# A change to a kernel

A Trainium2 kernel in raw Bass for eight cores. Each change is traced through the code before it is run; then its result is given, and at the end why.

## The inputs

From the reference program:

~~~python
kernel_name = 'mk_seq_postln_d1_jaxref_1024_cd1a77'
~~~

The reference program's inputs, by name, type and shape, before any split over the cores:

~~~text
L0_attn_x: float32 [16, 2048, 1024]
L0_attn_w_qkv: float32 [1024, 3072]
L0_attn_w_out: float32 [2048, 1024]
L0_attn_alpha: float32 [16]
L0_attn_beta: float32 [16]
L0_ffn_w_gate: int32 [3072, 1024]
L0_ffn_w_up: int32 [3072, 1024]
L0_ffn_w_down: int32 [1024, 3072]
~~~

## The kernel

This version passes the check below. Parts that the changes do not touch are left out, as marked.

~~~python
import numpy as np
import ml_dtypes
from contextlib import ExitStack
import concourse.bass as bass
import concourse.mybir as mybir
from concourse.bass_utils import run_bass_kernel_spmd
F32 = mybir.dt.float32
BF16 = mybir.dt.bfloat16
I32 = mybir.dt.int32
AF = mybir.ActivationFunctionType
OP = mybir.AluOpType
NCORE = 8
SEQ = 2
T = 2048
DM = 1024
NH = 16
ST = 512
NST = T // ST
NCH = ST // 128
NJ = DM // 128
NU = 3072 // 128
NCK = NU // 2
NPR = NJ // 2
NSG = SEQ * NST
NR = 14
NR0 = 8
NHELD = 3
W_STEPS = 2 * NJ
N_STEPS = NU
NSTEP = NSG * W_STEPS + (NSG - 1) * N_STEPS
S127_2 = float(np.float32(1.0) / (np.float32(127.0) * np.float32(127.0)))
INV_EPS = 1.0e6
CV = {
# ... lines 34 to 40 left out
PE_PRO = ("k0 q0 v0 k1 den0.0 den0.1 q1 v1 tx0 tx1 tx2 tx3 k2 hk0 den1.0 den1.1 "
# ... lines 42 to 45 left out
PE_CY = ("k0 w0 v0 w1 q0 n0.0 den0.0 n0.1 den0.1 k1 n1.0 n1.1 v1 q1 "
# ... lines 47 to 49 left out
ACT_PRO = ("ek0 eq0 ek1 rc0.0 rc0.1 eq1 ex0 ex1 ex2 ex3 ek2 rc1.0 rc1.1 xk0 "
# ... lines 51 to 55 left out
ACT_CY = ("ek0 sqa0 eq0 sqa1 rc0.0 rc0.1 ek1 sqb0 eq1 sqb1 "
# ... lines 57 to 59 left out
DVE_PRO = ("kphi0 sk0.0 sk0.1 qphi0 dr0.0 dr0.1 kv0 sv0.0 sv0.1 stc0 nu0.0 "
# ... lines 61 to 73 left out
DVE_CY = ("kphi0 sk0.0 sk0.1 z0.0 z0.1 z0.2 z0.3 kv0 sv0.0 sv0.1 z1.0 z1.1 "
# ... lines 75 to 82 left out
PE_END = ("w0 w1 n0.0 n0.1 n1.0 n1.1 g0 g1 g2 g3 g4 g5 g6 g7 g8 g9 g10 g11 "
          "g12 g13 g14 g15 g16 g17 g18 g19 g20 g21 g22 g23 f0 f1 f2 f3")
ACT_END = ("sqa0 sqa1 s0 s1 sqb0 s2 sqb1 s3 s4 s5 s6 s7 s8 s9 s10 s11 s12 s13 "
           "s14 s15 s16 s17 s18 s19 s20 s21 s22 s23 fsq0 fsq1 fsq2 fsq3")
DVE_END = ("z0.0 z0.1 z0.2 z0.3 z1.0 z1.1 nma0 z1.2 z1.3 nma1 y0 y1 r0.0 r0.1 "
# ... lines 88 to 91 left out
FROM_NEXT = ("k", "v", "q", "den", "ek", "eq", "rc", "kphi", "sk", "kv", "sv",
             "qphi", "dr", "stc", "nu", "of", "wp", "tx",
             "ex")
HELD = ("hk", "hv", "hq", "xk", "xv", "xq")
W_PARTS = {"wa": range(0, 4), "wb": range(4, 6), "wc": range(6, NJ)}
FROM_LAST = ("n", "r", "nmb", "sqb", "o")
# ... lines 98 to 112 left out
def w_step(sg, h2, j):
    return (0 if sg == 0 else W_STEPS + 40 * (sg - 1)) + h2 * NJ + j
def n_step(sg, h2, m):
    return W_STEPS + 40 * sg + (W_STEPS if sg + 1 < NSG else 0) + h2 * NCK + m
def ring_source(n):
    if n < W_STEPS:
        return "w", 0, n // NJ, n % NJ
    sg, r = divmod(n - W_STEPS, 40)
    if sg + 1 < NSG:
        if r < W_STEPS:
            return "w", sg + 1, r // NJ, r % NJ
        r -= W_STEPS
    return "n", sg, r // NCK, r % NCK
def g_last(m):
    return 0
def u_last(m):
    return 0
def d_last(i):
    return 1 if i % 3 == 2 else 0
def gu_cast(kind, M):
    last = g_last if kind == "g" else u_last
    return M // NCK <= last(M % NCK)
def gu_stored(kind, M):
    last = g_last if kind == "g" else u_last
    return M // NCK == last(M % NCK)
def is_cast(n):
    kind, sg, h2, i = ring_source(n)
    return sg == 0 if kind == "w" else sg <= d_last(h2 * NCK + i)
def is_stored(n):
    kind, sg, h2, i = ring_source(n)
    return sg == (0 if kind == "w" else d_last(h2 * NCK + i))
def ring_slot(n):
    return n % NR0 if n < W_STEPS else (n - W_STEPS) % NR
def ring_last(n):
    if n < W_STEPS + NR0:
        return n - NR0
    return n - NR if n >= W_STEPS + NR else -1
def ring_next(n):
    return n + NR0 if n < W_STEPS else n + NR
def ring_loads(n):
    return 16 * sum(is_cast(k) == is_cast(n) and ring_slot(k) == ring_slot(n)
                    for k in range(n + 1))
def held(idx):
    return NPR <= idx < NPR + NHELD
def held_no(t, a):
    return 3 * a + "kvq".index(t)
def live(idx):
    return idx - min(max(idx - NPR, 0), NHELD)
def gu_loads(kind, M):
    return 16 * sum(gu_cast(kind, k) == gu_cast(kind, M)
                    for k in range(M % 3, M + 1, 3))
def gu_stores(kind, M):
    return 16 * sum(gu_stored(kind, k) for k in range(M % 3, M + 1, 3))
def ring_stores(n):
    return 16 * sum(is_stored(k) and ring_slot(k) == ring_slot(n)
                    for k in range(n + 1))
def build_nc():
    nc = bass.Bass("TRN2", target_bir_lowering=False,
                   dynamic_dma_scratch_size=8192)
    x_in = nc.dram_tensor("x", [SEQ, T, DM], F32, kind="ExternalInput").ap()
    wq_in = nc.dram_tensor("wq", [12, 128, 2048], F32,
                           kind="ExternalInput").ap()
    wo_in = nc.dram_tensor("wo", [W_STEPS, 128, 1024], F32,
                           kind="ExternalInput").ap()
    wg_in = nc.dram_tensor("wg", [NCK, 128, 2048], I32,
                           kind="ExternalInput").ap()
    wu_in = nc.dram_tensor("wu", [NCK, 128, 2048], I32,
                           kind="ExternalInput").ap()
    wd_in = nc.dram_tensor("wd", [N_STEPS, 128, 1024], I32,
                           kind="ExternalInput").ap()
    ab_in = nc.dram_tensor("ab", [1, 2 * NH], F32, kind="ExternalInput").ap()
    cv_in = nc.dram_tensor("cv", [128, 8], F32, kind="ExternalInput").ap()
    ident_in = nc.dram_tensor("ident", [128, 128], BF16,
                              kind="ExternalInput").ap()
    bones_in = nc.dram_tensor("bones", [128, 128], BF16,
                              kind="ExternalInput").ap()
    ones1_in = nc.dram_tensor("ones1", [1, 128], F32, kind="ExternalInput").ap()
    out_d = nc.dram_tensor("out", [SEQ, T, DM], F32, kind="ExternalOutput").ap()
    wq_s = nc.dram_tensor("wq_s", [12, 128, 2048], BF16, kind="Internal").ap()
    wg_s = nc.dram_tensor("wg_s", [NCK, 128, 2048], BF16, kind="Internal").ap()
    wu_s = nc.dram_tensor("wu_s", [NCK, 128, 2048], BF16, kind="Internal").ap()
    wo_s = nc.dram_tensor("wo_s", [W_STEPS, 128, 1024], BF16,
                          kind="Internal").ap()
    wd_s = nc.dram_tensor("wd_s", [N_STEPS, 128, 1024], BF16,
# ... lines 197 to 199 left out
    def sb(name, cols, dt, parts=128):
        return e(nc.sbuf_tensor(name, [parts, cols], dt))
# ... lines 202 to 210 left out
    wq_buf = sb("wq_buf", 3 * 2048, BF16)
    wg_buf = sb("wg_buf", 3 * 2048, BF16)
    wu_buf = sb("wu_buf", 3 * 2048, BF16)
    ring = sb("ring", NR * 1024, BF16)
    xT = sb("xT", NJ * ST, BF16)
    work = sb("work", NCH * DM, F32)
# ... lines 217 to 226 left out
    sgb = [sb(f"sgb{i}", ST, BF16) for i in range(4)]
    hbuf = sb("hbuf", NU * ST, BF16)
    junk = sb("junk", DM, BF16)
    stat = sb("stat", 48, F32)
    for name, (idx, val) in CV.items():
        nc.const_aps.register(F32, val, cv_sb[:, idx:idx + 1])
    A_ps = e(nc.psum_tensor("A_ps", [128, 1024], F32))
    B_ps = e(nc.psum_tensor("B_ps", [128, 1024], F32))
    C_ps = e(nc.psum_tensor("C_ps", [128, 1024], F32))
    D_ps = e(nc.psum_tensor("D_ps", [128, 1024], F32))
    def bank(c):
        return (C_ps, D_ps)[c // 2][:, (c % 2) * 512:(c % 2) * 512 + 512]
    def w_bank(sg, h2, c):
        if sg == NSG - 1 and h2 == 1:
            return f_bank(c // 2, c % 2)
        return bank(c)
    def n_bank(sg, h2, c):
        return w_bank(sg + 1, h2, c)
    def f_bank(c, h2):
        return (A_ps, B_ps, C_ps, D_ps)[c][:, h2 * 512:h2 * 512 + 512]
    def f_tile(i):
        if i < 14:
            return ring[:, i * 1024:i * 1024 + 1024]
        if i < 22:
            return runs[:, (i - 14) * 512:(i - 14) * 512 + 512].bitcast(BF16)
        return ebuf[:, (i - 22) * 512:(i - 22) * 512 + 512].bitcast(BF16)
    def ring_at(n):
        return ring[:, ring_slot(n) * 1024:ring_slot(n) * 1024 + 1024]
    def wq_home(idx, t):
        if idx == 2:
            return ring[:, NR0 * 1024 + t * 2048:NR0 * 1024 + (t + 1) * 2048]
        buf = wg_buf if idx == 0 else wu_buf if idx == 1 else wq_buf
        return buf[:, t * 2048:(t + 1) * 2048]
    def held_at(t, a):
        if a == 2:
            return wq_home(2, "kqv".index(t)).bitcast(F32)
        o = "kvq".index(t) * 2048 + a * 6144
        return hbuf[:, o:o + 2048].bitcast(F32)
    def held_bank(n):
        if n >= 6:
            return B_ps if n == 8 else A_ps
        return (C_ps, D_ps)[n % 2]
    def t_bank(c):
        return bank(c).bitcast(BF16).rearrange("p (j t) -> p j t", j=NJ)
    def t_cols(dst, c):
        return dst.ap().rearrange("p (j t) -> p j t", j=NJ)[
            :, :, c * 128:(c + 1) * 128]
    def sem(name):
        return e(nc.semaphore(name))
    s_const = sem("s_const")
    s_x0 = [sem(f"s_x0{i}") for i in range(NCH)]
    s_xbf = [sem(f"s_xbf{i}") for i in range(NSG)]
    s_xt = sem("s_xt")
    s_yt = sem("s_yt")
    s_wq = [sem(f"s_wq{i}") for i in range(3)]
    s_wg = [sem(f"s_wg{i}") for i in range(3)]
    s_wu = [sem(f"s_wu{i}") for i in range(3)]
    s_ring = [sem(f"s_ring{i}") for i in range(NR)]
    c_wq = [sem(f"c_wq{i}") for i in range(12)]
    c_wg = [sem(f"c_wg{i}") for i in range(3)]
    c_wu = [sem(f"c_wu{i}") for i in range(3)]
    c_ring = [sem(f"c_ring{i}") for i in range(NR)]
    s_out = sem("s_out")
    s_wdl = sem("s_wdl")
    s_fin = sem("s_fin")
    st_wq = [sem(f"st_wq{i}") for i in range(12)]
    st_wg = [sem(f"st_wg{i}") for i in range(3)]
    st_wu = [sem(f"st_wu{i}") for i in range(3)]
    st_ring = [sem(f"st_ring{i}") for i in range(NR)]
    p_bc = sem("p_bc")
    p_tx = sem("p_tx")
# ... lines 298 to 302 left out
    p_held = sem("p_held")
    p_ring = sem("p_ring")
    p_g = sem("p_g")
    p_u = sem("p_u")
    p_f = sem("p_f")
    a_ex = sem("a_ex")
    a_held = sem("a_held")
    a_ey = sem("a_ey")
    a_dec = sem("a_dec")
    a_k = sem("a_k")
    a_q = sem("a_q")
    a_ln = sem("a_ln")
    a_rc = sem("a_rc")
# ... lines 316 to 324 left out
    v_kv = sem("v_kv")
    v_q = sem("v_q")
    v_scan = sem("v_scan")
    v_st = sem("v_st")
    v_dr = sem("v_dr")
    v_nu = sem("v_nu")
    v_of = sem("v_of")
    v_z = sem("v_z")
    v_add = sem("v_add")
    v_nma = sem("v_nma")
    v_nmb = sem("v_nmb")
    v_y1 = sem("v_y1")
    v_h = sem("v_h")
    v_r2 = sem("v_r2")
    v_o = sem("v_o")
    def cvap(name, parts=128):
        return cv_sb[0:parts, CV[name][0]:CV[name][0] + 1]
    def ring_landed(eng, n):
        eng.wait_ge((c_ring if is_cast(n) else s_ring)[ring_slot(n)], ring_loads(n))
    def gu_landed(eng, kind, M):
        if kind == "g":
            done = c_wg if gu_cast(kind, M) else s_wg
        else:
            done = c_wu if gu_cast(kind, M) else s_wu
        eng.wait_ge(done[M % 3], gu_loads(kind, M))
    def wq_landed(eng, idx, t):
        if idx < NPR:
            eng.wait_ge(c_wq[3 * idx + t], 16)
        elif idx < 2 * NPR:
            eng.wait_ge(c_wq[9 + t], 16)
        else:
            eng.wait_ge(s_wq[t], 16 * (idx - 2 * NPR + 1))
    def wq_stored(eng, i):
        eng.wait_ge(st_wq[i], 16)
    def gu_kept(eng, kind, m):
        M = (g_last(m) if kind == "g" else u_last(m)) * NCK + m
        eng.wait_ge((st_wg if kind == "g" else st_wu)[m % 3],
                    gu_stores(kind, M))
    def ring_stored(eng, n):
        if is_stored(n):
            eng.wait_ge(st_ring[ring_slot(n)], ring_stores(n))
    def wo_kept(eng, i):
        ring_stored(eng, w_step(0, i // NJ, i % NJ))
    def wd_kept(eng, i):
        ring_stored(eng, n_step(d_last(i), i // NCK, i % NCK))
    def x_t(sg):
        return xT if sg else y1T
    def two(ap):
        return ap.rearrange("p (o t) -> p o t", o=2)
    def q_twice(a, jj):
        return qb[a % 2][:, jj * 512:(jj + 1) * 512].rearrange(
            "p (o t) -> p o t", o=1).broadcast_to([128, 2, 512])
    def ks_runs(jj):
        return runs[:, jj * 2048 + 1024:jj * 2048 + 2048]
    def kv_runs(jj):
        return runs[:, jj * 2048:jj * 2048 + 1024]
    block = e(nc.Block())
    @block.sync
    def _(s):
        for dst, src in ((cv_sb, cv_in), (bones_sb, bones_in),
                         (ident_sb, ident_in), (ones1_sb, ones1_in), (ab_sb, ab_in)):
            s.dma_start(out=dst[:], in_=src).then_inc(s_const, 16)
        def store_wq(i):
            wq_landed(s, i // 3, i % 3)
            s.dma_start(out=wq_s[i], in_=wq_home(i // 3, i % 3)).then_inc(
                st_wq[i], 16)
        def store_ring(n):
            if n < NSTEP and is_stored(n):
                kind, sg, h2, i = ring_source(n)
                ring_landed(s, n)
                s.dma_start(
                    out=wo_s[h2 * NJ + i] if kind == "w" else wd_s[h2 * NCK + i],
                    in_=ring_at(n)).then_inc(st_ring[ring_slot(n)], 16)
        def x_transpose(sg):
            s.wait_ge(s_xbf[sg], 64)
            s.wait_ge(p_q, live(4 * sg))
            for c in range(NCH):
                s.dma_start(
                    out=t_cols(xT, c),
                    in_=xy[sg % 3][:, c * DM:(c + 1) * DM].rearrange(
                        "p (j f) -> p j f", j=NJ),
                    transpose=True).then_inc(s_xt, 16)
        def y1_transpose(sg):
            for c in range(NCH):
                s.wait_ge(v_y1, sg * 4 + c + 1)
                s.wait_ge(p_u, NU * sg)
                s.dma_start(
                    out=t_cols(y1T, c),
                    in_=xy[sg % 3][:, c * DM:(c + 1) * DM].rearrange(
                        "p (j f) -> p j f", j=NJ),
                    transpose=True).then_inc(s_yt, 16)
        def load_wq(idx, t):
            i = 3 * (idx % NPR) + t
            wq_stored(s, i)
            if idx == 2 * NPR:
                wq_stored(s, 9 + t)
            s.wait_ge((p_k, p_q, p_v)[t], live(idx))
            s.dma_start(out=wq_buf[:, t * 2048:(t + 1) * 2048],
                        in_=wq_s[i]).then_inc(s_wq[t], 16)
        def load_gu(M):
            sg, m = divmod(M, NCK)
            slot = M % 3
            for kind, buf, src, used, done in (
                    ("g", wg_buf, wg_s, p_g, s_wg),
                    ("u", wu_buf, wu_s, p_u, s_wu)):
                if gu_cast(kind, M):
                    continue
                gu_kept(s, kind, m)
                if gu_stored(kind, M - 3):
                    gu_kept(s, kind, (M - 3) % NCK)
                s.wait_ge(used, 2 * (M - 2))
                s.dma_start(out=buf[:, slot * 2048:(slot + 1) * 2048],
                            in_=src[m]).then_inc(done[slot], 16)
        def store_gu(kind, M):
            if M >= NSG * NCK or not gu_stored(kind, M):
                return
            slot = M % 3
            buf, dst, st = ((wg_buf, wg_s, st_wg) if kind == "g"
                            else (wu_buf, wu_s, st_wu))
            gu_landed(s, kind, M)
            s.dma_start(out=dst[M % NCK],
                        in_=buf[:, slot * 2048:(slot + 1) * 2048]).then_inc(
                            st[slot], 16)
        def load_ring(n):
            if n >= NSTEP or is_cast(n):
                return
            kind, sg, h2, i = ring_source(n)
            i += h2 * (NJ if kind == "w" else NCK)
            if kind == "w":
                wo_kept(s, i)
            else:
                wd_kept(s, i)
            if ring_last(n) >= 0:
                s.wait_ge(p_ring, ring_last(n) + 1)
                ring_stored(s, ring_last(n))
            else:
                s.wait_ge(v_kv, NPR + NHELD)
                s.wait_ge(a_q, NPR + NHELD)
            s.dma_start(out=ring_at(n), in_=(wo_s if kind == "w" else wd_s)[i]
                        ).then_inc(s_ring[ring_slot(n)], 16)
        def load_f(i):
            if i == 0:
                s.wait_ge(p_ring, NSTEP)
            elif i == 14:
                s.wait_ge(v_of, 2 * NPR * NSG)
            elif i == 22:
                s.wait_ge(v_q, NPR * NSG)
            wd_kept(s, i)
            s.dma_start(out=f_tile(i), in_=wd_s[i]).then_inc(s_wdl, 16)
        def store_last(c):
            r0 = (NST - 1) * ST + c * 128
            s.wait_ge(v_o, 4 * (NSG - 1) + c + 1)
            s.dma_start(out=out_d[SEQ - 1, r0:r0 + 128, :],
                        in_=work[:, c * DM:(c + 1) * DM]).then_inc(s_fin, 16)
        for i in range(12):
            store_wq(i)
        for n in range(NR0):
            store_ring(n)
        for M in (0, 2, 1):
            store_gu("g", M)
        for M in (0, 2, 1):
            store_gu("u", M)
        for kind, sg, a, b in steps("", PE_C0, PE_CY, PE_END):
            if kind in ("k", "v", "q"):
                idx = sg * NPR + a
                if idx + 1 < NPR * NSG:
                    load_wq(idx + 1, "kqv".index(kind))
                if kind == "q" and a == NPR - 1 and sg + 1 < NSG:
                    x_transpose(sg + 1)
            elif kind == "hk":
                for n in range(NR0, NR0 + 4):
                    store_ring(n)
            elif kind == "hv":
                for n in range(NR0 + 4, 2 * NR0):
                    store_ring(n)
            elif kind == "w" and sg:
                for j in range(NJ):
                    store_ring(w_step(sg, a, j) + 6)
                    load_ring(ring_next(w_step(sg, a, j)))
            elif kind == "n":
                for m in range(6 * b, 6 * b + 6):
                    store_ring(n_step(sg, a, m) + 6)
                    load_ring(ring_next(n_step(sg, a, m)))
                if a == 0 and b == 0 and sg + 1 < NSG:
                    y1_transpose(sg + 1)
            elif kind == "g" and a % 2 == 1:
                m = a // 2
                if sg or m:
                    store_gu("g", sg * NCK + m + 2)
                    store_gu("u", sg * NCK + m + 2)
                if sg == 0 and m == 1:
                    for n in range(W_STEPS, W_STEPS + NR0):
                        load_ring(n)
                if sg == 0 and m == 6:
                    for n in range(W_STEPS + NR0, W_STEPS + NR):
                        load_ring(n)
                M = sg * NCK + m + 3
                if M < NSG * NCK:
                    load_gu(M)
                if sg == NSG - 1 and a < 16:
                    for i in range(3):
                        load_f(m * 3 + i)
            elif kind == "f":
                store_last(a)
        s.wait_ge(s_fin, 64)
    @block.gpsimd
    def _(g):
        def cast_x(sg):
            sq, st = divmod(sg, NST)
            if sg >= 3:
                g.wait_ge(v_r2, 8 * (sg - 2))
            for c in range(NCH):
                r0 = st * ST + c * 128
                g.dma_start(out=xy[sg % 3][:, c * DM:(c + 1) * DM],
                            in_=x_in[sq, r0:r0 + 128, :]).then_inc(
                                s_xbf[sg], 16)
        def cast_x0():
            for c in range(NCH):
                g.dma_start(out=xy[0][:, c * DM:(c + 1) * DM],
                            in_=x_in[0, c * 128:c * 128 + 128, :]).then_inc(
                                s_x0[c], 16)
        def cast_wq(i):
            g.dma_start(out=wq_home(i // 3, i % 3),
                        in_=wq_in[i]).then_inc(c_wq[i], 16)
        def cast_gu(kind, M):
            if M >= NSG * NCK or not gu_cast(kind, M):
                return
            slot = M % 3
            buf, src, used, done = ((wg_buf, wg_in, p_g, c_wg) if kind == "g"
                                    else (wu_buf, wu_in, p_u, c_wu))
            if M >= 3:
                g.wait_ge(used, 2 * (M - 2))
                if gu_stored(kind, M - 3):
                    gu_kept(g, kind, (M - 3) % NCK)
            else:
                a = 0 if kind == "g" else 1
                g.wait_ge((p_k, p_q, p_v)[M], a + 1)
                g.wait_ge(p_held, held_no("kqv"[M], a) + 1)
                wq_stored(g, 3 * a + M)
            g.dma_start(out=buf[:, slot * 2048:(slot + 1) * 2048],
                        in_=src[M % NCK]).then_inc(done[slot], 16)
        def cast_ring(n):
            if n >= NSTEP or not is_cast(n):
                return
            kind, sg, h2, i = ring_source(n)
            if ring_last(n) >= 0:
                g.wait_ge(p_ring, ring_last(n) + 1)
                ring_stored(g, ring_last(n))
            src = wo_in[h2 * NJ + i] if kind == "w" else wd_in[h2 * NCK + i]
            g.dma_start(out=ring_at(n), in_=src).then_inc(
                c_ring[ring_slot(n)], 16)
        def store_out(sg):
            sq, st = divmod(sg, NST)
            for c in range(NCH):
                r0 = st * ST + c * 128
                g.wait_ge(v_o, 4 * sg + c + 1)
                g.dma_start(out=out_d[sq, r0:r0 + 128, :],
                            in_=work[:, c * DM:(c + 1) * DM]).then_inc(
                                s_out, 16)
        cast_x0()
        for i in range(6):
            cast_wq(i)
        cast_x(1)
        for i in range(6, 12):
            cast_wq(i)
        for n in range(NR0):
            cast_ring(n)
        for M in (0, 2, 1):
            cast_gu("g", M)
        for M in (0, 2, 1):
            cast_gu("u", M)
        for n in range(NR0, NR0 + 6):
            cast_ring(n)
        for kind, sg, a, b in steps("", PE_C0, PE_CY, PE_END):
            if kind == "w":
                for j in range(6 if sg == 0 and a == 0 else 0, NJ):
                    cast_ring(ring_next(w_step(sg, a, j)))
            elif kind == "n":
                for m in range(6 * b, 6 * b + 6):
                    cast_ring(ring_next(n_step(sg, a, m)))
            elif kind == "g" and a % 2 == 1:
                M = sg * NCK + a // 2 + 3
                cast_gu("g", M)
                cast_gu("u", M)
                if sg == 0 and a == 5:
                    cast_x(2)
                if sg and a == 3:
                    store_out(sg - 1)
                    if sg + 2 < NSG:
                        cast_x(sg + 2)
        g.wait_ge(s_out, 64 * (NSG - 1))
    @block.tensor
    def _(t):
        t.wait_ge(v_dec, 1)
        t.wait_ge(s_const, 80)
        t.matmul(A_ps[:, 0:2 * NH], ones1_sb[:], dtmp_sb[:], start=True,
                 stop=True).then_inc(p_bc, 1)
        def qkv_group(sg, wts, ps):
            for sub in range(2):
                woff = sub * 1024
                for ki in range(NJ):
                    m = t.matmul(
                        ps[:, sub * 512:sub * 512 + 512],
                        wts[:, woff + ki * 128:woff + (ki + 1) * 128],
                        x_t(sg)[:, ki * ST:(ki + 1) * ST],
                        start=(ki == 0), stop=(ki == NJ - 1))
            return m
        def transposes(src, c, done):
            for j in range(NJ):
                m = t.transpose(t_bank(c)[:, j, :],
                                src[:, c * DM + j * 128:c * DM + j * 128 + 128],
                                ident_sb[:])
            m.then_inc(done, 1)
        def unit(wbuf, U, ps):
            woff = (U // 2 % 3) * 2048 + U % 2 * 1024
            for ki in range(NJ):
                m = t.matmul(
                    ps[:, U % 2 * 512:U % 2 * 512 + 512],
                    wbuf[:, woff + ki * 128:woff + (ki + 1) * 128],
                    y1T[:, ki * ST:(ki + 1) * ST],
                    start=(ki == 0), stop=(ki == NJ - 1))
            return m
        for c in range(NCH):
            t.wait_ge(s_x0[c], 16)
            transposes(xy[0], c, p_tx)
        n_kv = n_den = 0
        for kind, sg, a, b in steps(PE_PRO, PE_C0, PE_CY, PE_END):
            idx = sg * NPR + a
            if kind == "k":
                if a == 0 and sg == 0:
                    t.wait_ge(v_ex, NCH)
                elif a == 0:
                    t.wait_ge(s_xt, 64 * (sg - 1))
                if idx == 0:
                    t.wait_ge(v_dc, 1)
                elif idx == NPR + NHELD:
                    t.wait_ge(a_held, 3 * NHELD - 1)
                else:
                    t.wait_ge(a_q, idx)
                wq_landed(t, idx, 0)
                qkv_group(sg, wq_home(idx, 0), A_ps).then_inc(p_k, 1)
# ... lines 666 to 673 left out
            elif kind == "q":
                t.wait_ge(a_k, idx + 1)
                wq_landed(t, idx, 1)
                qkv_group(sg, wq_home(idx, 1), A_ps).then_inc(p_q, 1)
            elif kind in ("hk", "hv", "hq"):
# ... lines 679 to 683 left out
                elif n == 6:
                    t.wait_ge(a_q, NPR)
                elif n == 7:
                    t.wait_ge(a_held, 7)
# ... lines 688 to 693 left out
            elif kind == "den":
                t.wait_ge(v_dr, 2 * idx + b + 1)
                t.wait_ge(v_kv, n_kv)
                if n_den:
                    t.wait_ge(a_ln, n_den)
                if idx == NPR + 1 and b == 0:
                    t.wait_ge(a_held, 3 * NHELD)
                for dec in range(2):
# ... lines 702 to 707 left out
            elif kind == "tx":
                t.wait_ge(s_xbf[1], 64)
                t.wait_ge(v_ex, NCH)
                transposes(xy[1], a, p_tx)
            elif kind == "ty" and sg == 0:
                t.wait_ge(v_z, 8)
                t.wait_ge(v_y1, a + 1)
                transposes(xy[0], a, p_ty)
            elif kind in ("w", "wp") or kind in W_PARTS:
                h2, js = a, W_PARTS.get(kind, range(NJ))
                if kind == "wp":
                    h2, js = 0, range(a, b + 1)
                elif sg == 0 and a == 0:
                    js = range(6, NJ)
                for j in js:
# ... lines 723 to 726 left out
                    for dec in range(2):
                        kt = dec * NJ + j
                        for c in range(NCH):
                            if j == 0 and dec == 0:
                                if h2 == 1 and sg == NSG - 1:
                                    t.wait_ge(a_q, NPR * NSG)
                                    t.wait_ge(a_ln, 2 * NPR * NSG)
                                elif h2 == 1:
                                    t.wait_ge(v_z, 8 * sg + c + 1)
                                elif sg == 0 and c == 0:
                                    t.wait_ge(a_held, 6)
                                elif sg and c == 0:
                                    t.wait_ge(a_sil, NU * sg)
                                elif sg and c == 2:
                                    t.wait_ge(v_h, NU * sg)
                            m = t.matmul(
# ... lines 743 to 745 left out
                                ring_at(n)[:, dec * 512:dec * 512 + 512],
                                start=(j == 0 and dec == 0),
                                stop=(j == NJ - 1 and dec == 1))
                    m.then_inc(p_ring, 1)
            elif kind == "n":
                for k in range(6 * b, 6 * b + 6):
                    n = n_step(sg, a, k)
                    ring_landed(t, n)
                    for half in range(2):
                        kt = 2 * k + half
                        for c in range(NCH):
# ... lines 757 to 764 left out
                            m = t.matmul(
                                n_bank(sg, a, c),
                                hbuf[:, kt * ST + c * 128:
                                     kt * ST + (c + 1) * 128],
                                ring_at(n)[:, half * 512:half * 512 + 512],
                                start=(kt == 0), stop=(kt == NU - 1))
                    m.then_inc(p_ring, 1)
            elif kind == "g":
                U = sg * NU + a
                M = U // 2
                if a == 0 and sg == 0:
                    t.wait_ge(a_ey, NCH)
                elif a == 0:
                    t.wait_ge(s_yt, 64 * sg)
                r_done = 8 * (sg - 1) + (4 if sg + 1 < NSG else 0) + a + 1
                if a >= 2:
                    t.wait_ge(a_sil, U - 1)
                elif sg:
                    t.wait_ge(v_r2, r_done)
                gu_landed(t, "g", M)
                unit(wg_buf, U, C_ps).then_inc(p_g, 1)
                if a >= 2:
                    t.wait_ge(v_h, U - 1)
                elif sg:
                    t.wait_ge(v_r2, r_done + 2)
                gu_landed(t, "u", M)
                unit(wu_buf, U, D_ps).then_inc(p_u, 1)
            elif kind == "f":
                if a == 0:
                    t.wait_ge(s_wdl, 16 * N_STEPS)
                if a < 2:
                    t.wait_ge(v_r2, 8 * (NSG - 2) + 4 + 2 * a + 2)
                elif a == 2:
                    t.wait_ge(a_sil, NU * NSG)
                for h2 in range(2):
                    for kt in range(NU):
                        if a == 0 and h2 == 0:
                            t.wait_ge(v_h, NU * sg + kt + 1)
                        m = t.matmul(
                            f_bank(a, h2),
                            hbuf[:, kt * ST + a * 128:kt * ST + a * 128 + 128],
                            f_tile(h2 * NCK + kt // 2)[
                                :, kt % 2 * 512:kt % 2 * 512 + 512],
                            start=(kt == 0), stop=(kt == NU - 1))
                    m.then_inc(p_f, 1)
    @block.scalar
    def _(s):
# ... lines 812 to 818 left out
        for kind, sg, a, b in steps(ACT_PRO, ACT_C0, ACT_CY, ACT_END):
            idx = sg * NPR + a
            n = 2 * idx + b
            if kind == "ex":
                s.wait_ge(p_tx, NCH + a + 1)
                s.activation(t_cols(xT, a), t_bank(a), AF.Copy).then_inc(
                    a_ex, 1)
            elif kind == "ey" and sg == 0:
                s.wait_ge(p_ty, a + 1)
                s.activation(t_cols(y1T, a), t_bank(a), AF.Copy).then_inc(
# ... lines 829 to 836 left out
            elif kind == "ek":
# ... lines 838 to 847 left out
                if idx:
                    s.wait_ge(v_kv, idx)
                s.activation(kphi[:], k_from, AF.Relu).then_inc(a_k, 1)
            elif kind == "eq":
                if held(idx):
# ... lines 853 to 858 left out
                if idx > 1:
                    s.wait_ge(v_nu, 2 * (idx - 1))
                s.activation(qb[a % 2][:], q_from, AF.Relu).then_inc(a_q, 1)
            elif kind == "rc":
                s.wait_ge(p_den, n + 1)
# ... lines 864 to 911 left out
            elif kind == "s":
                U = sg * NU + a
                s.wait_ge(p_g, U + 1)
                if U >= 4:
                    s.wait_ge(v_h, U - 3)
                s.activation(sgb[U % 4][:],
                             C_ps[:, U % 2 * 512:U % 2 * 512 + 512], AF.Silu,
                             scale=cvap("inv127")).then_inc(a_sil, 1)
    @block.vector
    def _(v):
# ... lines 922 to 937 left out
        v.wait_ge(v_dc, 5)
        def scans(sg, a, jj, src, dst, kd):
            j = 2 * a + jj
            for dec in range(2):
                sidx = j * 4 + kd * 2 + dec
                v.tensor_tensor_scan(
                    dst[:, dec * 512:(dec + 1) * 512],
                    dcols_sb[:, dec * 8 + j:dec * 8 + j + 1]
                    .broadcast_to([128, 512]),
                    src[:, jj * 512:(jj + 1) * 512],
                    0.0 if sg % NST == 0 else states_sb[:, sidx:sidx + 1],
                    OP.mult, OP.add).then_inc(v_scan, 1)
        n_add = 0
        for kind, sg, a, b in steps(DVE_PRO, DVE_C0, DVE_CY, DVE_END):
            idx = sg * NPR + a
            n = 2 * idx + b
            if kind == "kphi":
                v.wait_ge(a_k, idx + 1)
                v.scalar_tensor_tensor(kphi[:], ebuf[:], 1.0, kphi[:],
                                       OP.min, OP.add).then_inc(v_kphi, 1)
# ... lines 958 to 977 left out
            elif kind == "qphi":
                v.wait_ge(a_q, idx + 1)
                q = qb[a % 2]
                v.scalar_tensor_tensor(q[:], ebuf[:], 1.0, q[:], OP.min,
# ... lines 982 to 1008 left out
            elif kind == "z":
                if b == 0:
                    v.wait_ge(p_ring, w_step(sg, a, NJ - 1) + 1)
                    if sg == 0:
                        for c in range(NCH):
# ... lines 1014 to 1028 left out
                v.tensor_tensor(nm, sums[:, 2 * a:2 * a + 2, 0],
                                sums[:, 2 * a:2 * a + 2, 1],
                                OP.add).then_inc(v_add, 1)
                n_add += 1
                v.wait_ge(v_add, n_add)
                v.tensor_scalar(nm, nm, -1.0 / DM, None,
                                OP.mult).then_inc(v_nma, 1)
            elif kind == "y":
                v.wait_ge(a_rsta, 2 * sg + a + 1)
                v.wait_ge(v_z, 8 * (sg + 1))
                for c in (2 * a, 2 * a + 1):
                    v.tensor_scalar(
                        xy[sg % 3][:, c * DM:(c + 1) * DM],
                        work[:, c * DM:(c + 1) * DM],
                        stat[:, 8 + c:9 + c], stat[:, 16 + c:17 + c],
                        OP.add, OP.mult).then_inc(v_y1, 1)
            elif kind == "h":
                U = sg * NU + a
                v.wait_ge(a_sil, U + 1)
                v.wait_ge(p_u, U + 1)
                v.tensor_tensor(hbuf[:, a * ST:(a + 1) * ST],
                                D_ps[:, U % 2 * 512:U % 2 * 512 + 512],
                                sgb[U % 4][:], OP.mult).then_inc(v_h, 1)
            elif kind == "r":
                v.wait_ge(p_ring, n_step(sg, a, NCK - 1) + 1)
                v.wait_ge(v_y1, 4 * min(sg + 2, NSG))
                o = b * DM + a * 512
                v.scalar_tensor_tensor(
                    work[:, o:o + 512], n_bank(sg, a, b), S127_2,
                    xy[sg % 3][:, o:o + 512], OP.mult, OP.add,
                    accum_out=stat[:, 24 + 2 * b + a:24 + 2 * b + a + 1]
                ).then_inc(v_r2, 1)
            elif kind == "nmb":
                sums = stat[:, 24:32].rearrange("p (c u) -> p c u", u=2)
                nm = stat[:, 32 + 2 * a:34 + 2 * a]
                v.wait_ge(v_r2, 8 * sg + 4 + 2 * a + 2)
                v.tensor_tensor(nm, sums[:, 2 * a:2 * a + 2, 0],
                                sums[:, 2 * a:2 * a + 2, 1],
                                OP.add).then_inc(v_add, 1)
                n_add += 1
                v.wait_ge(v_add, n_add)
# ... lines 1070 to 1104 left out
def _prep_weights(w_qkv, w_out, w_gate, w_up, w_down):
    def tile_kmaj(w, t):
        return (w[:, t * 128:(t + 1) * 128].reshape(NJ, 128, 128)
                .transpose(1, 0, 2).reshape(128, NJ * 128))
    wq = np.empty((12, 128, 2048), dtype=np.float32)
    for pr in range(NPR):
        for t, first in enumerate((8, 0, 16)):
            for sub in range(2):
                wq[3 * pr + t][:, sub * 1024:(sub + 1) * 1024] = tile_kmaj(
                    w_qkv, first + 2 * pr + sub)
    wo = np.empty((W_STEPS, 128, 1024), dtype=np.float32)
    for h2 in range(2):
        for j in range(NJ):
# ... lines 1118 to 1166 left out
def kernel(L0_attn_x, L0_attn_w_qkv, L0_attn_w_out, L0_attn_alpha,
           L0_attn_beta, L0_ffn_w_gate, L0_ffn_w_up, L0_ffn_w_down):
    in_maps = make_inputs(L0_attn_x, L0_attn_w_qkv, L0_attn_w_out,
                          L0_attn_alpha, L0_attn_beta, L0_ffn_w_gate,
                          L0_ffn_w_up, L0_ffn_w_down)
    nc = build_nc()
    res = run_bass_kernel_spmd(nc, in_maps, core_ids=list(range(NCORE)))
    out = np.concatenate(
        [np.asarray(r["out"], dtype=np.float32) for r in res.results], axis=0)
    return out.reshape(16, T, DM)
~~~

## The check

Each version is built for the chip and then run in the instruction-level simulator with its race detector on. The run must end, and the outputs must be finite and agree with the reference within bounds. A version can fail by a data race, a semaphore race, a deadlock, NaN or inf, wrong values, a read of memory that it has not written, or a refusal by the build. The simulator fills memory that was never written with NaN and refuses most reads of bytes that still belong to an earlier tile.

## Change 1, to the kernel above

~~~diff
--- before.py
+++ after.py
@@ -158,11 +158,18 @@
     return 3 * a + "kvq".index(t)
 def live(idx):
     return idx - min(max(idx - NPR, 0), NHELD)
+def early(M):
+    return 3 <= M < 6
+def early_no(kind, M):
+    return M - 3 + (3 if kind == "u" else 0)
+def gu_before(M):
+    return M - 6 if 6 <= M < 9 else M - 3
 def gu_loads(kind, M):
-    return 16 * sum(gu_cast(kind, k) == gu_cast(kind, M)
+    return 16 * sum(gu_cast(kind, k) == gu_cast(kind, M) and not early(k)
                     for k in range(M % 3, M + 1, 3))
 def gu_stores(kind, M):
-    return 16 * sum(gu_stored(kind, k) for k in range(M % 3, M + 1, 3))
+    return 16 * sum(gu_stored(kind, k) and not early(k)
+                    for k in range(M % 3, M + 1, 3))
 def ring_stores(n):
     return 16 * sum(is_stored(k) and ring_slot(k) == ring_slot(n)
                     for k in range(n + 1))
@@ -262,6 +269,15 @@
             return wq_home(2, "kqv".index(t)).bitcast(F32)
         o = "kvq".index(t) * 2048 + a * 6144
         return hbuf[:, o:o + 2048].bitcast(F32)
+    def gu_home(kind, M):
+        if not early(M):
+            buf = wg_buf if kind == "g" else wu_buf
+            return buf[:, M % 3 * 2048:M % 3 * 2048 + 2048]
+        if kind == "u" and M > 3:
+            o = 6144 + (0 if M == 4 else 4096)
+            return hbuf[:, o:o + 2048]
+        o = (0, 4096, 6144)[M - 3] if kind == "g" else 2048
+        return ring[:, o:o + 2048]
     def held_bank(n):
         if n >= 6:
             return B_ps if n == 8 else A_ps
@@ -342,6 +358,9 @@
     def ring_landed(eng, n):
         eng.wait_ge((c_ring if is_cast(n) else s_ring)[ring_slot(n)], ring_loads(n))
     def gu_landed(eng, kind, M):
+        if early(M):
+            eng.wait_ge(c_wq[early_no(kind, M)], 32)
+            return
         if kind == "g":
             done = c_wg if gu_cast(kind, M) else s_wg
         else:
@@ -358,6 +377,9 @@
         eng.wait_ge(st_wq[i], 16)
     def gu_kept(eng, kind, m):
         M = (g_last(m) if kind == "g" else u_last(m)) * NCK + m
+        if early(M):
+            eng.wait_ge(st_wq[early_no(kind, M)], 32)
+            return
         eng.wait_ge((st_wg if kind == "g" else st_wu)[m % 3],
                     gu_stores(kind, M))
     def ring_stored(eng, n):
@@ -438,13 +460,12 @@
         def store_gu(kind, M):
             if M >= NSG * NCK or not gu_stored(kind, M):
                 return
-            slot = M % 3
-            buf, dst, st = ((wg_buf, wg_s, st_wg) if kind == "g"
-                            else (wu_buf, wu_s, st_wu))
+            st = (st_wg if kind == "g" else st_wu)[M % 3]
+            if early(M):
+                st = st_wq[early_no(kind, M)]
             gu_landed(s, kind, M)
-            s.dma_start(out=dst[M % NCK],
-                        in_=buf[:, slot * 2048:(slot + 1) * 2048]).then_inc(
-                            st[slot], 16)
+            s.dma_start(out=(wg_s if kind == "g" else wu_s)[M % NCK],
+                        in_=gu_home(kind, M)).then_inc(st, 16)
         def load_ring(n):
             if n >= NSTEP or is_cast(n):
                 return
@@ -460,6 +481,11 @@
             else:
                 s.wait_ge(v_kv, NPR + NHELD)
                 s.wait_ge(a_q, NPR + NHELD)
+            if W_STEPS <= n < W_STEPS + NR0:
+                kind2, M = (("g", 3), ("u", 3), ("g", 4), ("g", 5))[
+                    (n - W_STEPS) // 2]
+                s.wait_ge(p_g if kind2 == "g" else p_u, 2 * M + 2)
+                gu_kept(s, kind2, M)
             s.dma_start(out=ring_at(n), in_=(wo_s if kind == "w" else wd_s)[i]
                         ).then_inc(s_ring[ring_slot(n)], 16)
         def load_f(i):
@@ -509,14 +535,19 @@
                     y1_transpose(sg + 1)
             elif kind == "g" and a % 2 == 1:
                 m = a // 2
-                if sg or m:
-                    store_gu("g", sg * NCK + m + 2)
-                    store_gu("u", sg * NCK + m + 2)
-                if sg == 0 and m == 1:
-                    for n in range(W_STEPS, W_STEPS + NR0):
-                        load_ring(n)
+                if sg == 0 and m == 0:
+                    store_gu("u", 4)
+                    store_gu("g", 3)
+                    store_gu("u", 3)
+                elif sg == 0 and m == 1:
+                    store_gu("g", 4)
+                    store_gu("g", 5)
+                    store_gu("u", 5)
+                elif sg == 0 and (m < 5 or 8 <= m < 11):
+                    store_gu("g", m + (4 if m < 5 else 1))
+                    store_gu("u", m + (4 if m < 5 else 1))
                 if sg == 0 and m == 6:
-                    for n in range(W_STEPS + NR0, W_STEPS + NR):
+                    for n in range(W_STEPS, W_STEPS + NR):
                         load_ring(n)
                 M = sg * NCK + m + 3
                 if M < NSG * NCK:
@@ -553,9 +584,9 @@
             buf, src, used, done = ((wg_buf, wg_in, p_g, c_wg) if kind == "g"
                                     else (wu_buf, wu_in, p_u, c_wu))
             if M >= 3:
-                g.wait_ge(used, 2 * (M - 2))
-                if gu_stored(kind, M - 3):
-                    gu_kept(g, kind, (M - 3) % NCK)
+                g.wait_ge(used, 2 * (gu_before(M) + 1))
+                if gu_stored(kind, gu_before(M)):
+                    gu_kept(g, kind, gu_before(M) % NCK)
             else:
                 a = 0 if kind == "g" else 1
                 g.wait_ge((p_k, p_q, p_v)[M], a + 1)
@@ -563,6 +594,19 @@
                 wq_stored(g, 3 * a + M)
             g.dma_start(out=buf[:, slot * 2048:(slot + 1) * 2048],
                         in_=src[M % NCK]).then_inc(done[slot], 16)
+        def cast_early(kind, M):
+            if kind == "u" and M == 4:
+                g.wait_ge(a_k, NPR + 2)
+            elif kind == "u" and M == 5:
+                g.wait_ge(a_q, NPR + 2)
+            else:
+                n = NJ + (2 if kind == "u" else (0, 4, 6)[M - 3])
+                g.wait_ge(p_ring, n + 2)
+                ring_stored(g, n)
+                ring_stored(g, n + 1)
+            g.dma_start(out=gu_home(kind, M),
+                        in_=(wg_in if kind == "g" else wu_in)[M]).then_inc(
+                            c_wq[early_no(kind, M)], 16)
         def cast_ring(n):
             if n >= NSTEP or not is_cast(n):
                 return
@@ -599,15 +643,20 @@
             if kind == "w":
                 for j in range(6 if sg == 0 and a == 0 else 0, NJ):
                     cast_ring(ring_next(w_step(sg, a, j)))
+                if sg == 0:
+                    for early_kind, M in (("g", 3), ("u", 4), ("u", 3),
+                                          ("g", 4), ("g", 5), ("u", 5)):
+                        cast_early(early_kind, M)
+                    cast_x(2)
             elif kind == "n":
                 for m in range(6 * b, 6 * b + 6):
                     cast_ring(ring_next(n_step(sg, a, m)))
             elif kind == "g" and a % 2 == 1:
-                M = sg * NCK + a // 2 + 3
-                cast_gu("g", M)
-                cast_gu("u", M)
-                if sg == 0 and a == 5:
-                    cast_x(2)
+                m = a // 2
+                M = sg * NCK + m + (6 if sg == 0 and m < 3 else 3)
+                if sg or not 3 <= m < 6:
+                    cast_gu("g", M)
+                    cast_gu("u", M)
                 if sg and a == 3:
                     store_out(sg - 1)
                     if sg + 2 < NSG:
@@ -635,8 +684,9 @@
                                 src[:, c * DM + j * 128:c * DM + j * 128 + 128],
                                 ident_sb[:])
             m.then_inc(done, 1)
-        def unit(wbuf, U, ps):
-            woff = (U // 2 % 3) * 2048 + U % 2 * 1024
+        def unit(kind, U, ps):
+            wbuf = gu_home(kind, U // 2)
+            woff = U % 2 * 1024
             for ki in range(NJ):
                 m = t.matmul(
                     ps[:, U % 2 * 512:U % 2 * 512 + 512],
@@ -782,13 +832,13 @@
                 elif sg:
                     t.wait_ge(v_r2, r_done)
                 gu_landed(t, "g", M)
-                unit(wg_buf, U, C_ps).then_inc(p_g, 1)
+                unit("g", U, C_ps).then_inc(p_g, 1)
                 if a >= 2:
                     t.wait_ge(v_h, U - 1)
                 elif sg:
                     t.wait_ge(v_r2, r_done + 2)
                 gu_landed(t, "u", M)
-                unit(wu_buf, U, D_ps).then_inc(p_u, 1)
+                unit("u", U, D_ps).then_inc(p_u, 1)
             elif kind == "f":
                 if a == 0:
                     t.wait_ge(s_wdl, 16 * N_STEPS)
~~~

### Trace

**Step 1. Diff, hunk by hunk.**
- `early`, `early_no`: new index helpers for M = 3, 4, 5; `gu_before` gives the unit before M in its slot, M - 6 for M = 6..8.
- `gu_loads`, `gu_stores`: early units leave the counts of `c_wg/c_wu` and `st_wg/st_wu`.
- `gu_home`: g3, u3, g4, g5 go to `ring` at 0, 2048, 4096, 6144; u4 to `hbuf[:, 6144:8192]`; u5 to `hbuf[:, 10240:12288]`.
- `gu_landed`, `gu_kept`: early units wait for 32 on `c_wq[0..5]` and `st_wq[0..5]`.
- `store_gu`: source and semaphore follow the new home.
- `load_ring`: n = 16..23 gains waits on `p_g/p_u` and on the early store.
- sync `g` steps: store order changed, and ring loads 16..29 move to m = 6.
- `cast_gu`: waits use `gu_before`.
- `cast_early`: new, issued at the sg 0 `w` step, with `cast_x(2)` moved there.
- gpsimd `g` steps: M = 6..8 are cast at m = 0..2, nothing at m = 3..5.
- `unit`: takes a kind and reads `gu_home`.

**Step 2. Counts of the ordinary slots.** NCK is 12, and M = 0..11 are both cast and stored, since `g_last` and `u_last` return 0. For slot 0 the loads are 0, 6, 9, so `gu_loads("g", 6)` is 32 and `gu_loads("g", 9)` is 48. Stores count the same way. Cast 6 waits `used >= 2` and the store of unit 0; cast 9 has `gu_before(9)` = 6 and waits `used >= 14` and the store of 6. Unit 12 is loaded at m = 9 after `gu_kept` of 0 and 9, and unit 9 is stored at m = 8. These counts agree.

**Step 3. Reuse of `c_wq` and `st_wq`.** Could a wait for 16 be met by the second increment? The first use of `c_wq[i]` ends in `store_wq(i)`. For i = 0..5 gpsimd executes `wq_stored(g, 3 * a + M)` inside `cast_gu` before any early cast, so the semaphore stands at 16 before the second DMA is issued. PE's own waits for 16 precede the matmuls behind `g.wait_ge((p_k, p_q, p_v)[M], a + 1)` and `g.wait_ge(p_held, held_no("kqv"[M], a) + 1)`. The second store waits `c_wq >= 32`. The Trainium skill's DMA page warns about two DMAs in flight on one semaphore; here the two are separated.

**Step 4. The ring homes.** Slots 0..7 last held w steps 8..15. For g5, n = 8 + 6 = 14: `g.wait_ge(p_ring, n + 2)` waits for 16, and `ring_stored` covers 14 and 15. For g3, n = 8, the wait is 10 with stores 8 and 9. The next writers are loads 16..23. At n = 16 the pair is ("g", 3), waiting `p_g >= 8` and the store at 32; at n = 23 it is ("g", 5), waiting `p_g >= 12` and its store. Reading and storing both close before the overwrite.

**Step 5. The `hbuf` homes, entry side.** `held_at` puts k of a = 1 at 6144 and q of a = 1 at 10240, each 2048 bf16 columns. Held indices are 4, 5, 6, so a = 1 is idx 5. `g.wait_ge(a_k, NPR + 2)` waits for 6, meaning idx 5's final Relu has completed; the q side does the same with `a_q`. ScalarE is a strict FIFO by the TensorE page of the Trainium skill, so an earlier read by the same engine precedes that. The held readers are finished before the cast writes.

**Step 6. The `hbuf` homes, exit side.** The next writer is VectorE: `v.tensor_tensor(hbuf[:, a * ST:(a + 1) * ST], ...)`. With ST = 512, a = 12..15 covers 6144..8191, exactly u4's bytes, and a = 20..23 covers u5's. Two readers must be done: PE and the store.

PE reads u4 at U = 8 and 9. `h` at a = 12 executes `v.wait_ge(p_u, U + 1)`, that is 13, so those matmuls are over.

The store is `s.dma_start(out=...wu_s[M % NCK], in_=gu_home(kind, M)).then_inc(st, 16)`, completing on `st_wq[4]`. Does any chain bring that completion to `h` 12?

- `h` waits only `a_sil >= 13` and `p_u >= 13`.
- `a_sil` 13 comes from `s`, which waits `p_g` and `v_h`.
- PE for U = 12 waits `gu_landed` of M = 6. Those casts wait `gu_kept` of unit 0.
- `cast_early` waits ring stores only; it does not wait its own later store.
- The new `load_ring` guard names g3, u3, g4 and g5, never u4 or u5.
- The waits for 32 on `st_wq[4]` are `gu_kept` in `load_gu`, the first in `load_gu(16)`, in a later supergroup.

None of these on the way to `h` 12 waits for the store of u4. Even its issue, on the sync queue at m = 0, is not fed back to VectorE. The printed `h` block is complete, and the diff has no VectorE hunk. The DMA read of `hbuf[:, 6144:8192]` and the VectorE write at a = 12 are therefore unordered.

**Step 7. The same for u5.** `h` at a = 20 waits `p_u >= 21`, which needs unit 10. Cast u10 waits the store of u7, which sync issues at m = 3, after u5's store at m = 1. The DMA page of the Trainium skill says completion is not FIFO per issuing engine, so that later store's increment does not prove that u5's has finished. This pair is unordered as well.

**Step 8. Remaining places.** `cast_early` sits under `if kind == "w"` with `if sg == 0`, so it runs once per such step. If both sg 0 halves are spelled `w`, it would run twice; the strings in `PE_C0` are left out and W_PARTS gives other spellings, so this is undecided. The deadlock question for `a_k >= 6` against PE's g6 also rests on those strings, and the cast order g3, u4, u3, g4, g5, u5 shows no cycle by itself. Operands: DMA into `ring` and `hbuf` as BF16 is an ordinary casting DMA issued from gpsimd, where the skill places casts. PE reads a [128, 128] stationary slice inside each home. No new buffer is allocated.

**Step 9. Forecast.** The ring homes were guarded for both reader and store; the `hbuf` homes are guarded for the reader only. The fault expected first is the store of u4 against `h` 12, then u5 against `h` 20. Neither ordering exists on any schedule, so a detector that follows semaphores should report it even where the store happens to finish in time. A double run of `cast_early` ranks behind as merely possible. The forecast is a data race in SBUF.

Verdict before the run: it fails with a data race (chance of passing: 14 in 100).

### Result

The version failed with a data race.

~~~text
RaceCondition: Single-core race (core 0)
WRITE(hbuf) without proper synchronization with prior op READ(hbuf) that updates st_wq4 to 32, but this WRITE only waited on st_wq4 >= 16. The prior op is SDMA packets on HWDGE queue of SP (qSPDynamicHW) engines 0,1,2,3,4,5,6,7,8,9,10,11,12,13,14,15 (#40 on engine 0).
Prior Instruction I-124 :  SP DMACopy out=[dt.bfloat16@wu_s_set+1048576:[[2048, 128], [1, 2048]]] in=[dt.bfloat16@hbuf_set+6144:[[12288, 128], [1, 2048]]] queue=qSPDynamicHW mode=Copy oob_is_err=True cce_op=AluOpType.bypass single_packet=False ant_dge_precooked=True  update:S[st_wq4]+=16
Current Instruction I-13265 : DVE TensorTensor out=[dt.bfloat16@hbuf_set+6144:[[12288, 128], [1, 512]]] in=[dt.float32@D_ps_set:[[1024, 128], [1, 512]], dt.bfloat16@sgb0_set:[[512, 128], [1, 512]]] op=AluOpType.mult  update:S[v_h]++1
~~~

## Trying a fix

Step 6 found this: I-124 is the store of u4 from `hbuf` column 6144, taking `st_wq4` to 32, and I-13265 is `h` at a = 12. Step 7's u5 store has the same gap on `st_wq[5]`. `h` must wait for each store before overwriting its home; casts precede those stores and cannot wait for them.

~~~diff
--- before.py
+++ after.py
@@ -1097,4 +1097,6 @@
                 v.wait_ge(a_sil, U + 1)
                 v.wait_ge(p_u, U + 1)
+                if sg == 0 and a in (12, 20):
+                    gu_kept(v, "u", 4 if a == 12 else 5)
                 v.tensor_tensor(hbuf[:, a * ST:(a + 1) * ST],
                                 D_ps[:, U % 2 * 512:U % 2 * 512 + 512],
~~~

Both waits resolve to 32 on `st_wq[4]` and `st_wq[5]`, and VectorE's order extends them to the rest of each home. Sync issues the two stores at m = 0 and m = 1, and PE already needs those casts for U = 8 and 10, so no cycle appears. The remaining risk is a later fault that the stopped run hid, in the moved ring loads or `cast_x(2)`, or a double cast from left-out strings. Chance of passing: 85 in 100.

The patched version passed the check.

The run confirms that nothing fails under the check once VectorE waits for both stores; the patched version was not run on a chip. The wait at a = 12 cures the reported fault: `h` at a = 12 now follows the completed read of u4's home. The sentence before the run that gives u5's store the same gap is wrong. `h` at a = 20 was already ordered after that store's read, through the store of u7, so the wait at a = 20 is not needed for this hazard, and no run left it out. The early casts and their homes stay, and the printed code shows no further place to mend.

## Why change 1 failed

A store reads its source until its DMA has done so, and a writer of those bytes must be ordered after that read. The store's full semaphore count gives that order. So does the full count of a later DMA that runs on the same queue and engines, because within one ring a later packet's write comes after an earlier packet's read. `h` at a = 12 had neither for u4's store. `p_u` shows that PE has finished with u4, not that the store has. Before the change the `h` lines were the same, but u4 lay in `wu_buf`, and the cast of unit 7 waited for its store through `gu_kept`. A chip could store overwritten bytes to `wu_s`; that depends on timing.

The trace in hindsight. Step 6 decided it: the pair, the bytes and the missing 32 match the message. These claims are false.

- Step 1, "ring loads 16..29 move to m = 6": only 16..23 moved, from m = 1; 24..29 were already loaded at m = 6.
- Step 6, "`cast_early` waits ring stores only": u4 and u5 wait `a_k` or `a_q` >= 6, and the other four also wait `p_ring`.

- Step 7, "This pair is unordered as well", and with it the u5 part of step 9: the store of u7 follows u5's store on the SP queue. Both move 128 partitions of the same shape, so both run on all 16 engines. The full count of u7's store therefore shows that u5's store has finished reading `hbuf`. The cast of u10 waits for that count, PE waits for the cast, and `h` at a = 20 waits for PE. Step 8's doubts about a second `cast_early` run and a deadlock rested on left-out strings; the pass shows that neither stops the patched version under this check.

To carry over. When a change parks data in a buffer that another engine later overwrites, and a DMA also stores that data, check that the overwriting engine is ordered after the store's read as well as after the compute reader. The store's own full count shows that, and so does the full count of a later DMA over the same rings; a count from an earlier store does not.
